# A change to a kernel

A Trainium2 kernel in raw Bass. Each change is traced through the code before it is run; then its result is given, and at the end why.

## The inputs

From the reference program:

~~~python
kernel_name = 'mk_flamingo_gated_d1_seqx_r8_e6acc1'
~~~

The reference program's inputs, by name, type and shape:

~~~text
x: float32 [16, 56, 128]
ctx_1024: float32 [16, 1500, 128]
mask_BxS2_bf1: bool [16, 1500]
g_xattn: float32 [1]
g_ffn: float32 [1]
L0_xattn_ln1_s: float32 [128]
L0_xattn_ln1_b: float32 [128]
L0_xattn_lnc_s: float32 [128]
L0_xattn_lnc_b: float32 [128]
L0_xattn_Wq: float32 [128, 1024]
L0_xattn_Wkv: float32 [128, 2048]
L0_xattn_null_kv: float32 [2, 64]
L0_xattn_Wo: float32 [1024, 128]
L0_xattn_lno_s: float32 [128]
L0_xattn_lno_b: float32 [128]
L0_ffn_wr: float32 [128, 8]
L0_ffn_br: float32 [8]
L0_ffn_w1: float32 [8, 128, 512]
L0_ffn_b1: float32 [8, 512]
L0_ffn_w2: float32 [8, 512, 128]
L0_ffn_b2: float32 [8, 128]
~~~

## The kernel

This version passes the check below. Parts that the changes do not touch are left out, as marked.

~~~python
import concourse.bass as bass
from concourse import mybir
from contextlib import ExitStack
def gated_cross_attention_moe_kernel(nc, x, ctx, mask, cols, rows, Wq, Wkv, Wo, wr, w1, b1, w2, b2,
                                     ident_f32, ident_f16, out):
    fp32, fp16 = mybir.dt.float32, mybir.dt.float16
    ALU = mybir.AluOpType
    ACT = mybir.ActivationFunctionType
    AX = mybir.AxisListType.X
    B, NQ, D = x.shape
    NKEY = ctx.shape[1]
    INNER = Wq.shape[1]
    H = 16
    DH = INNER // H
    NP = H // 2
    E, _, F = w1.shape
    FC = F // 128
    NC = 12
    CK = NKEY // NC
    R = H * NQ
    HR = R // 2
    RT = R // 128
    KC = NC // 3
    KB = KC * CK
    NMX = 3 * RT
    TT = 2 * NQ
    NT = B // 2
    NTOK = B * NQ
    GT = NT // 2
    NG = 2
    GTOK = GT * TT
    HC = NC // 2
    ZC = 8
    PB = 4
    ATT_SCALE = float(H) ** -0.5
    W_SCALE = 64.0
    SHIFT = 10 * 0.6931471805599453
    MASKED = 60000.0
    MASK_BIAS = 1.0e37
# ... lines 40 to 42 left out
    r_dram = nc.dram_tensor("r_scratch", (2, R), fp32, kind="Internal").ap()
    es = ExitStack()
    with es:
        def sb(name, shape, dt=fp32):
            return es.enter_context(nc.sbuf_tensor(name, shape, dt))
        def sem(name):
            return es.enter_context(nc.semaphore(name))
# ... lines 50 to 56 left out
        qh = sb("qh", [D, 2, R], fp16)
        ql = sb("ql", [D, 2, R], fp16)
        PP = sb("PP", [128, 2, PB, R], fp16)
# ... lines 60 to 91 left out
        T = sb("T", [D, D])
# ... lines 93 to 102 left out
        M = early[:, 0:H * D].rearrange("p (h d) -> p h d", d=D)
        Wq_s = early[:, 0:INNER]
        Wkv_s = early[:, INNER:3 * INNER]
        NH = 2 * FC * GTOK
# ... lines 107 to 141 left out
        S = es.enter_context(nc.psum_tensor("S", [128, 4, 512], fp32))
        A = es.enter_context(nc.psum_tensor("A", [128, 2, 512], fp32))
        X = es.enter_context(nc.psum_tensor("X", [128, 2, 512], fp32))
# ... lines 145 to 187 left out
        xt_copied = sem("xt_copied")
        sim_done = sem("sim_done")
        hi_done = sem("hi_done")
        e_done = sem("e_done")
        lo_done = sem("lo_done")
# ... lines 193 to 196 left out
        q_ready = sem("q_ready")
        qhi_done = sem("qhi_done")
        qlo_done = sem("qlo_done")
        null_done = sem("null_done")
        mx_ready = sem("mx_ready")
# ... lines 202 to 230 left out
        moe_fin = sem("moe_fin")
        h_ready = sem("h_ready")
        gh_done = sem("gh_done")
        gf_done = sem("gf_done")
        gl_done = sem("gl_done")
        ye_ready = sem("ye_ready")
        ye_done = sem("ye_done")
        fin_done = sem("fin_done")
        class Chain:
            def __init__(self, s, wait_ge):
                self.sem, self.wait_ge, self.base, self.n = s, wait_ge, 0, 0
            def wait(self):
                self.wait_ge(self.sem, self.base + self.n)
            def link(self, ins):
                ins.then_inc(self.sem, 1)
                self.n += 1
                self.wait()
        def waiter(eng, gate):
            def wait_ge(s, value):
                eng.wait_ge(s, value)
                if not isinstance(value, int):
                    eng.sem_inc(gate, 1)
            return wait_ge
        def ahead(b, c):
            return (b, c + 2) if c + 2 < NC else (b + 1, c + 2 - NC)
        Y_PE, Y_DVE, X1_DVE, XT_PE, XT_ACT = 9, 13, 22, 24, 29
        EXPERTS_SPLIT = {0: (0, 1), 1: (2, 3), B - 2: (4, 5), B - 1: (6, 7)}
        EXPERTS_LOADED = {0: (2, 3), 1: (4, 5), B - 2: (6, 7)}
        def flags(b):
            return dict(main=b >= 0, prep=b + 1 < B, znext=b + 2 < B, load=b + 3 < B,
                        tail=b >= 1, b_ge2=b >= 2, y=b >= 2 and b % 2 == 0, t0y=b >= 3 and b % 2 == 1,
                        prev=b >= 0, wexp=EXPERTS_SPLIT.get(b, ()), wload=EXPERTS_LOADED.get(b, ()),
                        group=b == B - 1)
        MAXIMA = {0: (0, 1, 2), 1: (3, 4, 5), 2: (6, 7), 3: (8, 9, 10), 4: (11, 12), 5: (13, 14, 15), 6: (16, 17),
                  7: (18, 19, 20)}
        STATS = {8: range(0, 4), 9: range(4, 8), 11: range(8, 12)}
        STEADY = [flags(4), flags(5)]
        for f_ in STEADY:
            f_["load"] = True
        def iterate(eng, body, last):
            for b in (-1, 0, 1):
                body(b, b % 2, flags(b))
            with eng.Fori(2, last - 1, 2) as i:
                body(i, 0, STEADY[0])
                body(i + 1, 1, STEADY[1])
            for b in range(last, B):
                body(b, b % 2, flags(b))
        block = es.enter_context(nc.Block())
        @block.sync
        def _(sp):
            sp.dma_start(x_s[:, :, :], x_v).then_inc(ld_x, 16)
            sp.dma_start(Wq_s, Wq).then_inc(ld_wq, 16)
            sp.dma_start(raw[:, 0], ctx_v[0]).then_inc(ld_ctx[0], 16)
            sp.dma_start(Wkv_s[:, 0:INNER], Wkv[:, 0:INNER]).then_inc(ld_wk, 16)
            with nc.allow_non_contiguous_dma("the mask's 12-byte runs"):
                sp.dma_start(mask_s[:, :, :], mask.rearrange("b (p c) -> p b c", c=NC)).then_inc(ld_m, 16)
            sp.dma_start(Wkv_s[:, INNER:2 * INNER], Wkv[:, INNER:2 * INNER]).then_inc(ld_wv, 16)
            sp.dma_start(raw[:, 1], ctx_v[1]).then_inc(ld_ctx[1], 16)
            sp.dma_start(Wo_s[:, :, :], Wo.rearrange("(t p) n -> p t n", p=128)).then_inc(ld_wo, 16)
            sp.dma_start(rows_s[:, :], rows.partition_broadcast(TT)).then_inc(ld_f, 16)
            for dst, src in ((wr_s[:, :], wr), (b1_s[:, :], b1.rearrange("e (f p) -> (e f) p", p=128)),
                             (b2_s[:, :], b2)):
                sp.dma_start(dst, src).then_inc(ld_f, 16)
            def load_expert(e):
                if e >= 2:
                    sp.wait_ge(wsplit, e - 1)
                sp.dma_start(wst[:, e % 2, 0, :], w1[e]).then_inc(ld_we[e % 2], 16)
                sp.dma_start(wst[:, e % 2, 1, :].rearrange("p (f d) -> p f d", d=D),
                             w2[e].rearrange("(f p) d -> p f d", p=128)).then_inc(ld_we[e % 2], 16)
# ... lines 300 to 302 left out
            def move_null(n, p):
                wait_ge(null_done, 2 * n + 2)
                sp.dma_start(mx4[:, p, 3, :], nullrow[0:1, :].rearrange("o (r t) -> o r t", t=RT)).then_inc(null_in, 16)
            def turn(p, half):
                cs = slice(0, ZC) if half == 0 else slice(ZC, NC)
                for z, zT, landed in ((z_hi, zTh, zth_in), (z_lo, zTl, ztl_in)):
                    sp.dma_start_transpose(zT[:, p, cs, :],
                                           z[:, p, cs, :].rearrange("p c d -> p (c d)")).then_inc(landed[p][half], 16)
            def body(b, p, f):
                if f["tail"]:
                    wait_ge(a_copied, b)
                    if f["b_ge2"]:
                        wait_ge(tot_done, b - 1)
                    sp.dma_start(S7[:, :], Af[0:1, :].rearrange("o (r t) -> o r t", t=RT)).then_inc(s7_in, 16)
                if f["load"]:
                    wait_ge(zc_done, b + 2)
                    wait_ge(stats_done, b + 2)
                    sp.dma_start(raw[:, 1 - p], ctx_v[b + 3]).then_inc(ld_ctx[1 - p], 16)
                if f["prep"] and f["main"]:
                    wait_ge(split2_done, b + 2)
                    turn(1 - p, 1)
                if f["tail"]:
                    wait_ge(r_done, b)
                    sp.dma_start(r_dram[0, :].rearrange("(r t) -> r t", t=RT), R7[:, :]).then_inc(r_out, 16)
                    wait_ge(r_out, 16 * b)
                    if f["b_ge2"]:
                        wait_ge(an_done, b - 1)
                    sp.dma_start(Rb[:, :], r_dram[0:1, :].partition_broadcast(128)).then_inc(rb_in, 16)
                if f["znext"]:
                    if f["main"]:
                        wait_ge(sim_done, NC * b + NC)
                    wait_ge(split1_done, b + 3)
                    turn(p, 0)
                    if f["main"]:
                        wait_ge(t7_done, b + 1)
                    move_null(b + 2, p)
                for e in f["wload"]:
                    load_expert(e)
# ... lines 341 to 360 left out
        def _(pool):
            wait_ge = waiter(pool, pool_gate)
            ch = Chain(pool_step, wait_ge)
            def ln_small(s, m, r, t1, t2, eps, done=None, gain=1.0):
                n = m.shape[1]
                ch.link(pool.tensor_tensor(t1, s[:, :, 1], s[:, :, 4], ALU.add))
                ch.link(pool.tensor_scalar(m, t1, 0.5, 0.0, ALU.mult, ALU.add))
                ch.link(pool.tensor_tensor(t1, s[:, :, 1], s[:, :, 4], ALU.subtract))
                ch.link(pool.tensor_tensor(t2, t1, t1, ALU.mult))
                ch.link(pool.tensor_scalar(t1, t2, D / 4.0, float(D) * eps, ALU.mult, ALU.add))
                ch.link(pool.tensor_tensor(t2, s[:, :, 2], s[:, :, 5], ALU.add))
                ch.link(pool.tensor_tensor(t2, t1, t2, ALU.add))
                ch.link(pool.tensor_scalar(t1, t2, gain / D, 0.0, ALU.mult, ALU.add))
                ins = pool.tensor_tensor(r, t1, mhalf[0:m.shape[0], 0:n], ALU.pow)
                ins.then_inc(done, 1) if done else ch.link(ins)
            def wide(v):
                return v.unsqueeze(2).broadcast_to([CK, NC, D])
            def znorm():
                ln_small(st[:, :, :], mu[:, :], rs[:, :], tmp1[:, :], tmp2[:, :], 1e-6)
            def centre(p):
                ins = pool.tensor_tensor(zf[:, :, :], raw[:, p], wide(mu[:, :]), ALU.subtract)
                ins.then_inc(zc_done, 1)
                return ins
            def scale():
                ch.link(pool.tensor_tensor(zf[:, :, :], zf[:, :, :], wide(rs[:, :]), ALU.mult))
            def split(n, p, c0, done, hi_done=None):
                c1 = NC if c0 else ZC
                cols = mcol[:, n, c0:c1] if isinstance(n, int) else \
                    mcol[:, :, :].rearrange("p b c -> p (b c)")[:, bass.ds(n * NC + c0, c1 - c0)]
                ch.link(pool.tensor_copy(zh[:, p, c0:c1, 0], cols))
                hi, lo, z = zh[:, p, c0:c1, 1:D], zl[:, p, c0:c1, 1:D], zf[:, c0:c1, 1:D]
                ins = pool.tensor_scalar(hi, z, 1.0, 0.0, ALU.mult, ALU.add)
                if hi_done:
                    ins.then_inc(hi_done, 1)
                    wait_ge(hi_done, n + 1)
                else:
                    ch.link(ins)
                pool.tensor_tensor(lo, z, hi, ALU.subtract).then_inc(done, 1)
            def normalise(u):
                ch.link(pool.tensor_tensor(An[:, :, :], Af[:, :].rearrange("d (h n) -> d h n", n=NQ),
                                           Rb[:, :].rearrange("d (h n) -> d h n", n=NQ), ALU.mult))
                ch.link(pool.tensor_scalar(Anh[:, :, u, :], An[:, :, :], 1.0, 0.0, ALU.mult, ALU.add))
                pool.tensor_tensor(Anl[:, :, u, :], An[:, :, :], Anh[:, :, u, :], ALU.subtract).then_inc(an_done, 1)
            def total(n, p):
                wait_ge(s7_in, 16 * (n + 1))
                wait_ge(p0_done, n + 1)
                if not (isinstance(n, int) and n < 1):
                    wait_ge(r_done, n)
                pool.tensor_tensor(tot7[:, :], S7[:, :], P07[:, p, :], ALU.add).then_inc(tot_done, 1)
            def null_exponent(n, p):
                wait_ge(mneg_done, n + 1)
                if not (isinstance(n, int) and n < 1):
                    wait_ge(p0_done, n)
                pool.tensor_tensor(t7[:, :], mneg[:, :], mx4[:, p, 3, :], ALU.add).then_inc(t7_done, 1)
            def split_expert(e):
                w = wst[:, e % 2]
                pool.wait_ge(ld_we[e % 2], 32 * (e // 2 + 1))
                ch.link(pool.tensor_scalar(w, w, W_SCALE, 0.0, ALU.mult, ALU.add))
                ch.link(pool.tensor_scalar(wh[:, e], w, 1.0, 0.0, ALU.mult, ALU.add))
                pool.tensor_tensor(wl[:, e], w, wh[:, e], ALU.subtract).then_inc(wsplit, 1)
# ... lines 421 to 432 left out
            def ln_tiles(i, eps, n, gain=1.0):
                pool.wait_ge(x8_stats, i + 1)
                ln_small(st8[:, 0:n, :], mu8[:, 0:n], rs8[:, 0:n], t81[:, 0:n], t82[:, 0:n], eps, x8_small, gain)
# ... lines 436 to 439 left out
            def halves(i, cs):
                pool.wait_ge(xt_copied, i + 1)
                ch.link(pool.tensor_scalar(xTh[:, cs], xT[:, cs], 1.0, 0.0, ALU.mult, ALU.add))
                pool.tensor_tensor(xTl[:, cs], xT[:, cs], xTh[:, cs], ALU.subtract).then_inc(xhl_done, 1)
# ... lines 444 to 449 left out
            def body(b, p, f):
                if f["prep"] and f["main"]:
                    if f["tail"]:
                        wait_ge(pv_done, NC * b)
                        wait_ge(e_done, NC * b)
                    split(b + 1, 1 - p, ZC, split2_done, split2h_done)
                    rows = mbias[:, b + 1, :] if isinstance(b, int) else \
                        mbias[:, :, :].rearrange("p b c -> p (b c)")[:, bass.ds((b + 1) * NC, NC)]
                    pool.tensor_copy(mb[:, 1 - p, :], rows).then_inc(mb_done, 1)
                if f["znext"]:
                    wait_ge(stats_done, b + 3)
                    znorm()
                if f["tail"]:
                    total(b - 1, 1 - p)
                if f["znext"]:
                    wait_ge(split2_done, b + 2)
                    centre(p)
                    wait_ge(zc_done, b + 3)
                    scale()
                if f["group"]:
                    ln_tiles(1, 1e-6, GT)
                    ln_tiles(2, 1e-5, GT)
                if f["tail"]:
                    wait_ge(rb_in, 16 * b)
                    if f["b_ge2"] and p == 1:
                        wait_ge(y_ready, b - 1)
                    normalise(1 - p)
                if f["prep"] and f["main"]:
                    null_exponent(b + 1, 1 - p)
                if f["znext"]:
                    if f["main"]:
                        wait_ge(pv_done, NC * b + ZC)
                    split(b + 2, p, 0, split1_done)
                for e in f["wexp"]:
                    split_expert(e)
            LN_STEPS = 9
            PER = 1 + LN_STEPS + 1 + 2 + 2
# ... lines 487 to 511 left out
            def tiles(v):
                return v.unsqueeze(2).broadcast_to([TT, GT, D])
            def features(v):
                return v.unsqueeze(1).broadcast_to([TT, GT, D])
# ... lines 516 to 528 left out
        def _(act):
# ... lines 530 to 532 left out
            for s in range(6):
                dst = (WqT, WkT, WvT)[s // 2]
                act.wait_ge(wt_ready, s + 1)
                act.activation(dst[:, 4 * (s % 2):4 * (s % 2) + 4, :].rearrange("p t d -> p (t d)"),
                               X[:, s % 2, :], ACT.Copy,
                               scale=ATT_SCALE * W_SCALE if s < 2 else 1.0).then_inc(wt_copied, 1)
            def xt_copy(i, scale, bias):
                act.wait_ge(xt_ready, i + 1)
                act.activation(xT[:, (i % 2) * GTOK:(i % 2 + 1) * GTOK], (A[:, i] if i < 2 else X[:, 1])[:, 0:GTOK],
                               ACT.Identity, scale=scale, bias=bias).then_inc(xt_copied, 1)
            act.wait_ge(ld_cols, 16)
            xt_copy(0, ln1_s, ln1_b)
            xt_copy(1, ln1_s, ln1_b)
            for s in range(4):
                h0 = 8 * (s // 2) + s % 2
                act.wait_ge(g_ready, s + 1)
                act.activation(Gh[:, h0:h0 + 7:2, :], S[:, s, :].rearrange("p (t d) -> p t d", d=D),
                               ACT.Copy).then_inc(ghi_done, 1)
            def scores_of(c):
                return S[0:CK, 2 * (c % 2):2 * (c % 2) + 2, 0:HR]
            def exps(b, c, p):
                s = scores_of(c)
                act.wait_ge(sim_done, NC * b + c + 1)
                if not (isinstance(b, int) and NC * b + c < PB):
                    act.wait_ge(pv_done, NC * b + c + 1 - PB)
                if c == 0:
                    act.wait_ge(mb_done, b + 1)
                act.activation(s, s, ACT.Exp, bias=mb[:, p, c:c + 1]).then_inc(e_done, 1)
            def exps_hi(b, c):
                act.wait_ge(e_done, NC * b + c + 1)
                act.activation(Ph[:, c % PB, :].rearrange("p (a r) -> p a r", a=2), scores_of(c),
                               ACT.Copy).then_inc(hi_done, 1)
            def value_copy(k):
                h0 = 8 * (k // 2) + k % 2
                act.wait_ge(m_ready, k + 1)
                act.activation(M[:, h0:h0 + 7:2, :], A[:, k % 2, :].rearrange("p (t d) -> p t d", d=D),
                               ACT.Copy, scale=W_SCALE).then_inc(m_copied, 1)
            def queries(n, p, j):
                query_hi(n, p, j, X[:, j, 0:HR])
                if j == 0:
                    act.wait_ge(null_in, 16 * n)
                null_scores(j, X[0:1, j, 0:HR])
            def query_hi(n, p, j, bank):
                act.wait_ge(q_ready, 2 * n + j + 1)
                act.activation(qh[:, p, j * HR:(j + 1) * HR], bank, ACT.Identity,
                               scale=rowmask[:, 0:1], bias=rowbias[:, 0:1]).then_inc(qhi_done, 1)
            def queries_hi(n, p):
                for j in range(2):
                    query_hi(n, p, j, X[:, j, 0:HR])
            def queries_null(n):
                act.wait_ge(null_in, 16 * n)
                act.wait_ge(qlo_done, 2 * n + 2)
                act.activation(nullrow[0:1, :].rearrange("o (a r) -> o a r", a=2), X[0:1, :, 0:HR], ACT.Identity,
                               scale=1.0 / W_SCALE, bias=rowbias[0:1, 0:1]).then_inc(null_done, 2)
            def null_scores(j, row):
                act.activation(nullrow[0:1, j * HR:(j + 1) * HR], row, ACT.Identity,
                               scale=1.0 / W_SCALE, bias=rowbias[0:1, 0:1]).then_inc(null_done, 1)
            def body(b, p, f):
                nb, np_ = b + 1, 1 - p
                for c in range(NC):
                    exp_slot = (f["main"] and c + 2 < NC) or (f["prep"] and c + 2 >= NC)
                    shifts_early = c == 9 and f["prep"] and f["main"]
                    if c == 10 and f["znext"] and f["main"]:
                        queries_hi(b + 2, p)
                    if c == 11 and not f["main"]:
                        queries(b + 2, p, 1)
                    if exp_slot:
                        exps(*ahead(b, c), p if c + 2 < NC else np_)
                    if shifts_early:
                        shifts(nb, np_)
                    if exp_slot:
                        exps_hi(*ahead(b, c))
                    if c == 10 and f["znext"] and f["main"]:
                        queries_null(b + 2)
                    if c == 9 and not f["main"]:
                        shifts(nb, np_)
                    if c == 10 and not f["main"]:
                        act.wait_ge(nv_ready, 1)
                        act.activation(NVb[:, :], A[0:TT, 0, 0:D], ACT.Copy).then_inc(m_copied, 1)
                        act.wait_ge(b1_ready, 1)
                        act.activation(b1T[:, :], A[:, 1, 0:E * FC], ACT.Copy).then_inc(b1_copied, 1)
                    if c == 10 and not f["main"]:
                        queries(b + 2, p, 0)
                    if c == 2 and f["main"]:
                        null_weight(b, p)
                    if c == NC - 1 and f["main"] and f["prep"]:
                        a_copy(b, f["tail"])
                    if f["group"] and c == 9:
                        xt_copy(2, 1.0, 0.0)
            def shifts(nb, np_):
                act.wait_ge(mt_ready, nb + 1)
                act.activation(qh[0:1, np_, :].rearrange("o (r t) -> o r t", t=RT),
                               X[0:1, :, :].rearrange("o a r -> o (a r)")[:, 0:R]
                               .rearrange("o (t r) -> o r t", t=RT), ACT.Copy).then_inc(slot_done, 1)
            def null_weight(b, p):
                act.wait_ge(t7_done, b + 1)
                act.activation(P07[:, p, :], t7[:, :], ACT.Exp, bias=shift0[:, 0:1]).then_inc(p0_done, 1)
            def a_copy(b, b_ge1):
                act.wait_ge(pv_done, NC * b + NC)
                if b_ge1:
                    act.wait_ge(an_done, b)
                act.activation(Af[:, :].rearrange("d (a r) -> d a r", a=2), A[:, :, 0:HR],
                               ACT.Copy).then_inc(a_copied, 1)
            value_copy(0)
            for j in range(2):
                query_hi(0, 0, j, S[:, 2 + j, 0:HR])
            for j in range(2):
                null_scores(j, S[0:1, 2 + j, 0:HR])
            for k in range(1, 4):
                value_copy(k)
            act.wait_ge(ld_f, 16 * 4)
            act.activation(gates, gates, ACT.Tanh).then_inc(tanh_done, 1)
            body(-1, 1, flags(-1))
            for b in (0, 1):
                body(b, b % 2, flags(b))
            with act.Fori(2, B - 3, 2) as i:
                body(i, 0, STEADY[0])
                body(i + 1, 1, STEADY[1])
            body(B - 2, 0, flags(B - 2))
            body(B - 1, 1, flags(B - 1))
            def hidden(g):
                n, f = divmod(g, FC)
                s = S[:, g % 4, 0:GTOK]
                act.wait_ge(h_ready, g + 1)
                act.activation(s, s, ACT.Gelu, scale=1.0 / W_SCALE,
                               bias=b1T[:, FC * (n % E) + f:FC * (n % E) + f + 1]).then_inc(gf_done, 1)
                act.wait_ge(gf_done, g + 1)
                if n >= 2:
                    act.wait_ge(ye_ready, GT * (n - 1))
                act.activation(gh[:, n % 2, f, :], s, ACT.Copy).then_inc(gh_done, 1)
            def one_hot_copy(g):
                act.wait_ge(ohT_ready, g + 1)
                act.activation(onehT[:, g * GT:(g + 1) * GT, :].rearrange("e t n -> e (t n)"), X[0:E, 1, 0:GTOK],
                               ACT.Copy).then_inc(ohT_copied, 1)
            def bias2_copy(g):
                act.wait_ge(b2_ready, g + 1)
                if g:
                    act.wait_ge(moe_fin, g)
                act.activation(b2s[:, :, :].rearrange("p t d -> p (t d)"), X[0:TT, 1, :],
                               ACT.Copy).then_inc(b2_copied, 1)
# ... lines 673 to 685 left out
        def _(dve):
            ch = Chain(dve_step, dve.wait_ge)
            def stats(dst, src, n, done):
                for c in range(n):
                    ins = dve.bn_stats(dst[:, c, :], src[:, c, :])
                ins.then_inc(done, 1)
            def wide8(v, n=NT):
                return v.unsqueeze(2).broadcast_to([TT, n, D])
            def wide12(v):
                return v.unsqueeze(2).broadcast_to([CK, NC, D])
            def apply_norm(i, dst, src, n, done):
                dve.wait_ge(x8_small, i + 1)
                ch.link(dve.tensor_tensor(dst, src, wide8(mu8[:, 0:n], n), ALU.subtract))
                ins = dve.tensor_tensor(dst, dst, wide8(rs8[:, 0:n], n), ALU.mult)
                ch.link(ins) if done is None else ins.then_inc(done, 1)
            def build_t():
                dve.wait_ge(const_ready, 1)
                dve.wait_ge(ld_cols, 16)
                dve.wait_ge(ld_idf, 16)
                ch.link(dve.tensor_scalar(T[:, :], idf[:, :], lnc_s, None, ALU.mult))
                ch.link(dve.tensor_scalar(T[0:1, :], T[0:1, :], 0.0, lnc_s[0:1, :], ALU.mult, ALU.subtract))
                ch.link(dve.tensor_copy(T[:, 0:1], lnc_b))
                dve.tensor_copy(nvrep[:, :], nv_c.broadcast_to([128, TT])).then_inc(t_ready, 1)
            def mask_columns():
                dve.wait_ge(ld_m, 16)
                ch.link(dve.tensor_copy(maskf[:, :, :], mask_s[:, :, :]))
                ch.link(dve.tensor_scalar(mbias[:, :, :], maskf[:, :, :], 1.0, MASK_BIAS, ALU.subtract, ALU.mult))
                ch.link(dve.tensor_scalar(mbias[:, :, :], mbias[:, :, :], SHIFT - 2.0, None, ALU.add))
                dve.tensor_scalar(mcol[:, :, :], maskf[:, :, :], 1.0 - MASKED, MASKED, ALU.mult,
                                  ALU.add).then_inc(mask_ready, 1)
            def g_low(s):
                h0 = 8 * (s // 2) + s % 2
                dve.wait_ge(ghi_done, s + 1)
                dve.tensor_tensor(Gl[:, h0:h0 + 7:2, :], S[:, s, :].rearrange("p (t d) -> p t d", d=D),
                                  Gh[:, h0:h0 + 7:2, :], ALU.subtract).then_inc(glo_done, 1)
            def halves():
                dve.wait_ge(xt_copied, 3)
                ch.link(dve.tensor_copy(xTh[:, 0:GTOK], xT[:, 0:GTOK]))
                dve.tensor_tensor(xTl[:, 0:GTOK], xT[:, 0:GTOK], xTh[:, 0:GTOK], ALU.subtract).then_inc(xhl_done, 1)
# ... lines 725 to 777 left out
            def tokens():
                ts = slice(0, GT)
                dve.wait_ge(x8_small, 3)
                ch.link(dve.tensor_tensor(xn[:, ts, :], x_s[:, ts, :], wide8(mu8[:, 0:GT], GT), ALU.subtract))
                dve.tensor_tensor(xn[:, ts, :], xn[:, ts, :], wide8(rs8[:, 0:GT], GT), ALU.mult).then_inc(xt_in, 1)
            def route(g):
                ts = slice(g * GT, (g + 1) * GT)
                scg, eq, oh = sc[:, ts, :], eqm[:, ts, :], oneh[:, ts, :]
                erow_w = erow[:, :].unsqueeze(1).broadcast_to([TT, GT, E])
                dve.wait_ge(sc_ready, g + 1)
                dve.tensor_tensor(scg, X[0:TT, 1, 0:GT * E].rearrange("p (t e) -> p t e", e=E),
                                  br_r.unsqueeze(1).broadcast_to([TT, GT, E]), ALU.add).then_inc(sc_copied, 1)
                dve.wait_ge(sc_copied, g + 1)
                ch.link(dve.reduce_max(scm[:, ts], scg, AX))
                ch.link(dve.tensor_tensor(eq, scg, scm[:, ts].unsqueeze(2).broadcast_to([TT, GT, E]), ALU.is_equal))
                ch.link(dve.tensor_tensor(eq, eq, erow_w, ALU.mult))
                ch.link(dve.tensor_reduce(esel[:, ts], eq, AX, ALU.min))
                ch.link(dve.tensor_tensor(oh, erow_w, esel[:, ts].unsqueeze(2).broadcast_to([TT, GT, E]), ALU.is_equal))
                dve.tensor_scalar(onehs[:, ts, :], oh, 1.0 / W_SCALE, None, ALU.mult).then_inc(oneh_done, 1)
            def sub(b, c):
                k = c % PB
                dve.wait_ge(hi_done, NC * b + c + 1)
                dve.tensor_tensor(Pl[:, k, :].rearrange("p (a r) -> p a r", a=2),
                                  S[0:CK, 2 * (c % 2):2 * (c % 2) + 2, 0:HR],
                                  Ph[:, k, :].rearrange("p (a r) -> p a r", a=2), ALU.subtract).then_inc(lo_done, 1)
            def reciprocals(b):
                dve.wait_ge(tot_done, b + 1)
                dve.reciprocal(R7[:, :], tot7[:, :]).then_inc(r_done, 1)
            def take_y(b, bank):
                dve.wait_ge(y_ready, b)
                dst = y_s[:, :, :].rearrange("p t d -> p (t d)")
                lo_ = (b - 2) * (D // 2)
                v = dst[:, lo_:lo_ + D] if isinstance(b, int) else dst[:, bass.ds(lo_, D)]
                dve.scalar_tensor_tensor(v, X[0:TT, bank, 0:D], 1.0 / W_SCALE, NVb[:, :], ALU.mult,
                                         ALU.add).then_inc(y_done, 2)
            def queries(n, p, j, banks=X, early=False):
                if early:
                    dve.wait_ge(null_done, 2 * n + j + 1)
                else:
                    dve.wait_ge(qhi_done, 2 * n + j + 1)
                dve.scalar_tensor_tensor(ql[:, p, j * HR:(j + 1) * HR], banks[:, j, 0:HR], rowmask[:, 0:1],
                                         qh[:, p, j * HR:(j + 1) * HR], ALU.mult,
                                         ALU.subtract).then_inc(qlo_done, 1)
            def a_copy(b, b_ge1):
                dve.wait_ge(pv_done, NC * b + NC)
                if b_ge1:
                    dve.wait_ge(an_done, b)
                dve.tensor_copy(Af[:, :].rearrange("d (a r) -> d a r", a=2), A[:, :, 0:HR]).then_inc(a_copied, 1)
            def context_stats(n, p, ks, ld_value):
                if ks[0] == 0:
                    dve.wait_ge(zc_done, n)
                    dve.wait_ge(ld_ctx[p], ld_value)
                for k in ks:
                    ins = dve.bn_stats(st[:, k, :], raw[:, p, k, :])
                if ks[-1] == NC - 1:
                    ins.then_inc(stats_done, 1)
            def reduce(nb, np_, j):
                dve.wait_ge(mx_ready, NMX * nb + j + 1)
                dve.reduce_max(mx4[:, np_].rearrange("q k t -> q (k t)")[:, j:j + 1], X[:, j % 2, 0:KB],
                               AX).then_inc(mx_red, 1)
            def body(b, p, f):
                nb, np_ = b + 1, 1 - p
                for c in range(NC):
                    if f["prep"]:
                        for j in MAXIMA.get(c, ())[:2]:
                            reduce(nb, np_, j)
                    if c == 8 and f["prep"]:
                        dve.wait_ge(mx_red, NMX * (nb + 1))
                        dve.wait_ge(null_in, 16 * (nb + 1))
                        if f["prev"]:
                            dve.wait_ge(t7_done, nb)
                        dve.tensor_reduce(mneg[:, :], mx4[:, np_].rearrange("q k t -> q t k"), AX, ALU.max,
                                          negate=True).then_inc(mneg_done, 1)
                    if c == 10 and f["znext"] and f["main"]:
                        queries(b + 2, p, 0)
                        queries(b + 2, p, 1)
                    if c == 11 and not f["main"]:
                        queries(b + 2, p, 1, early=True)
                    if c in STATS and f["load"]:
                        context_stats(b + 3, 1 - p, STATS[c], 16 * ((b - p) // 2 + 2 + p) if isinstance(b, int)
                                      else (b - p) * 8 + 32 + 16 * p)
                    if (f["main"] and c + 2 < NC) or (f["prep"] and c + 2 >= NC):
                        sub(*ahead(b, c))
                    if c == 10 and not f["main"]:
                        queries(b + 2, p, 0, early=True)
                    if f["prep"]:
                        for j in MAXIMA.get(c, ())[2:]:
                            reduce(nb, np_, j)
                    if f["group"]:
                        if c == 0:
                            dve.wait_ge(y_done, NT)
                            stats(st8, y_s[:, 0:GT, :], GT, x8_stats)
                        if 2 <= c <= 4:
                            residual(2 * (c - 2))
                            residual(2 * (c - 2) + 1)
                        if c == 7:
                            tokens()
                        if c == 9:
                            halves()
                        if c == 11:
                            route(0)
                    if c == 4 and f["tail"]:
                        reciprocals(b - 1)
                    if c == NC - 1 and f["y"]:
                        take_y(b, 0)
            queries(0, 0, 0, S[:, 2:4, :], early=True)
            queries(0, 0, 1, S[:, 2:4, :], early=True)
            for b in (-1, 0, 1):
                body(b, b % 2, flags(b))
            n0 = ch.n
            with dve.Fori(2, B - 5, 2) as i:
                body(i, 0, STEADY[0])
                body(i + 1, 1, STEADY[1])
                assert ch.n == n0
            for b in range(B - 4, B):
                body(b, b % 2, flags(b))
            YB = [A[0:TT, 0, 0:D], A[0:TT, 1, 0:D], X[0:TT, 0, 0:D]]
            def gather(n, t):
                k, e = GT * n + t, n % E
                tile = (n // E) * GT + t
                dve.wait_ge(ye_ready, k + 1)
                if e == 0:
                    dve.tensor_scalar(moe[:, tile, :], YB[k % 3], onehs[:, tile, e:e + 1], None,
                                      ALU.mult).then_inc(ye_done, 1)
                else:
                    dve.wait_ge(ye_done, k - GT + 1)
                    dve.scalar_tensor_tensor(moe[:, tile, :], YB[k % 3], onehs[:, tile, e:e + 1], moe[:, tile, :],
                                             ALU.mult, ALU.add).then_inc(ye_done, 1)
            def low(g):
                n, f = divmod(g, FC)
                dve.wait_ge(gh_done, g + 1)
                dve.tensor_tensor(gl[n % 2][:, f, :], S[:, g % 4, 0:GTOK], gh[:, n % 2, f, :],
                                  ALU.subtract).then_inc(gl_done, 1)
            def finish(g):
                ts = slice(g * GT, (g + 1) * GT)
                dve.wait_ge(ye_done, GT * E * (g + 1))
                dve.wait_ge(b2_copied, g + 1)
                dve.tensor_tensor(moe[:, ts, :], moe[:, ts, :], b2s[:, :, :], ALU.add).then_inc(moe_fin, 1)
                dve.wait_ge(moe_fin, g + 1)
                dve.scalar_tensor_tensor(xn[:, ts, :], moe[:, ts, :], gates[:, 1:2], x_s[:, ts, :], ALU.mult,
                                         ALU.add).then_inc(fin_done, 1)
            for g in range(NG * E * FC):
                if g == 2:
                    a_copy(B - 1, True)
                low(g)
                if g >= FC:
# ... lines 924 to 941 left out
        def _(pe):
# ... lines 943 to 945 left out
            for s in range(6):
# ... lines 947 to 953 left out
                for i in range(4):
                    t = 4 * (s % 2) + i
                    o = X[:, s % 2, i * D:(i + 1) * D]
                    if s < 2:
                        ins = pe.transpose(o, Wq_s[:, t * 128:(t + 1) * 128], idf[:, :])
                    else:
                        w0 = (s // 2 - 1) * INNER + t * 128
                        ins = mm(o, Wkv_s[:, w0:w0 + 128], T[:, :], start=True, stop=True)
                ins.then_inc(wt_ready, 1)
            def head_product(s, i, lhs, rhs, bank):
                h = 8 * (s // 2) + s % 2 + 2 * i
                r0 = DH * (h % 2)
                return mm(bank[:, i * D:(i + 1) * D], lhs[r0:r0 + DH, h // 2, :], rhs[r0:r0 + DH, h // 2, :],
                          start=True, stop=True)
            def transpose_tokens(i, t0, bank):
                pe.wait_ge(xt_in, i + 1)
                for t in range(GT):
                    ins = pe.transpose(bank[:, t * TT:(t + 1) * TT], xn[:, t0 + t, :], idf[0:TT, 0:TT])
                ins.then_inc(xt_ready, 1)
# ... lines 973 to 980 left out
            def value_step(k):
                if k < 16:
                    s, i = divmod(k, 4)
                    if i == 0:
                        pe.wait_ge(*((xt_copied, s + 1) if s < 2 else (m_copied, s - 1)))
                    ins = head_product(s, i, WvT, Wo_s, A[:, s % 2, :])
                    if i == 3:
                        ins.then_inc(m_ready, 1)
                elif k < 16 + NP:
                    t = k - 16
                    if t == 0:
                        pe.wait_ge(m_copied, 3)
                    ins = mm(A[0:TT, 0, 0:D], nvrep[:, :], Wo_s[:, t, :], start=(t == 0), stop=(t == NP - 1))
                    if t == NP - 1:
                        ins.then_inc(nv_ready, 1)
                else:
                    pe.wait_ge(ld_f, 16 * 4)
                    pe.wait_ge(m_copied, 4)
                    pe.transpose(A[:, 1, 0:E * FC], b1_s[:, :], idf[0:E * FC, 0:E * FC]).then_inc(b1_ready, 1)
            def turned(n, p):
                return 16 * ((n - p) // 2 + 1) if isinstance(n, int) else (n - p) * 8 + 16
            def sim(b, c, p):
                if c == 0:
                    pe.wait_ge(slot_done, b + 1)
                    pe.wait_ge(qlo_done, 2 * b + 2)
                    for half in range(2):
                        pe.wait_ge(zth_in[p][half], turned(b, p))
                        pe.wait_ge(ztl_in[p][half], turned(b, p))
                if not (isinstance(b, int) and NC * b + c < 2):
                    pe.wait_ge(lo_done, NC * b + c - 1)
                for n, (z, q) in enumerate(((zTh, qh), (zTh, ql), (zTl, qh))):
                    for a in range(2):
                        ins = mm(S[:, 2 * (c % 2) + a, 0:HR], z[:, p, c, :], q[:, p, a * HR:(a + 1) * HR],
                                 start=(n == 0), stop=(n == 2))
                ins.then_inc(sim_done, 1)
            def pv(b, c, p, b_ge1, half):
                if c == 0 and half == 0:
                    if b_ge1:
                        pe.wait_ge(a_copied, b)
                    else:
                        pe.wait_ge(m_copied, 5)
                        pe.wait_ge(m_split, 1)
                        pe.wait_ge(b1_copied, 1)
                k, n = c % PB, 0
                if half == 0:
                    pe.wait_ge(hi_done, NC * b + c + 1)
                for z, q, a in ((zh, Ph, 0), (zh, Ph, 1), (zl, Ph, 0), (zl, Ph, 1), (zh, Pl, 0), (zh, Pl, 1)):
                    if n // 3 == half:
                        if n == 4:
                            pe.wait_ge(lo_done, NC * b + c + 1)
                        ins = mm(A[:, a, 0:HR], z[:, p, c, :], q[:, k, a * HR:(a + 1) * HR],
                                 start=(c == 0 and n < 2), stop=(c == NC - 1 and n >= 4))
                    n += 1
                if half == 1:
                    ins.then_inc(pv_done, 1)
            def queries(n, p, j, n_ge1, banks=X):
                if n_ge1 and j == 0:
                    pe.wait_ge(slot_done, n)
                xh, xl = (v[:, n * NQ:(n + 1) * NQ] if isinstance(n, int) else v[:, bass.ds(n * NQ, NQ)]
                          for v in (xTh, xTl))
                for i in range(H // 2):
                    h = j * (H // 2) + i
                    o = banks[:, j, i * NQ:(i + 1) * NQ]
                    mm(o, Gh[:, h, :], xh, start=True, stop=False)
                    mm(o, Gh[:, h, :], xl, start=False, stop=False)
                    ins = mm(o, Gl[:, h, :], xh, start=False, stop=True)
                ins.then_inc(q_ready, 1)
            def aux(b, p, c, part, f):
                nb, np_ = b + 1, 1 - p
                if part < len(MAXIMA.get(c, ())):
                    j = MAXIMA[c][part]
                    blk, t = divmod(j, RT)
                    if j == 0:
                        pe.wait_ge(zth_in[np_][0], turned(nb, np_))
                        if f["t0y"]:
                            pe.wait_ge(y_done, b - 1)
                        if f["main"]:
                            pe.wait_ge(qlo_done, 2 * nb + 2)
                            pe.wait_ge(null_done, 2 * nb + 2)
                        else:
                            pe.wait_ge(qhi_done, 2)
                    if j >= 2:
                        pe.wait_ge(mx_red, NMX * nb + j - 1)
                    if j == 2 * RT:
                        pe.wait_ge(zth_in[np_][1], turned(nb, np_))
                    mm(X[:, j % 2, 0:KB].rearrange("p (c k) -> p c k", k=CK), qh[:, np_, t:R:RT],
                       zTh[:, np_, blk * KC:(blk + 1) * KC, 0:CK], start=True, stop=True).then_inc(mx_ready, 1)
                    if not f["main"] and j % 2:
                        value_step(4 + j // 2)
                if c == 8 and not f["main"] and part == 1:
                    value_step(14)
                    value_step(15)
                if c == 8 and part == 2:
                    pe.wait_ge(mneg_done, nb + 1)
                    for t in range(RT):
                        ins = mm(X[0:1, t // 4, (t % 4) * 128:(t % 4 + 1) * 128], mneg[:, t:t + 1], idh[:, :],
                                 start=True, stop=True)
                    ins.then_inc(mt_ready, 1)
                    if not f["main"]:
                        for k in range(16, 17 + NP):
                            value_step(k)
                if c == (9 if f["main"] else 10) and part == 2 and f["znext"]:
                    queries(b + 2, p, 0, True)
                    queries(b + 2, p, 1, True)
            def project(b, bank):
                pe.wait_ge(an_done, b)
                for h in range(H):
                    ah, al = (v[:, h, :, :].rearrange("d u n -> d (u n)") for v in (Anh, Anl))
                    y = X[0:TT, bank, 0:D]
                    mm(y, ah, Mh[:, h, :], start=(h == 0), stop=False)
                    mm(y, ah, Ml[:, h, :], start=False, stop=False)
                    ins = mm(y, al, Mh[:, h, :], start=False, stop=(h == H - 1))
                ins.then_inc(y_ready, 2)
            def body(b, p, f):
                for c in range(NC):
                    scores = f["main"] if c + 2 < NC else f["prep"]
                    if c == 10 and f["main"]:
                        pv(b, c, p, f["tail"], 0)
                        pv(b, c, p, f["tail"], 1)
                    experts = f["group"] and c == NC - 1
                    if experts:
                        route(0)
                        pv(b, c, p, f["tail"], 0)
                        up(0)
                        up(1)
                        pv(b, c, p, f["tail"], 1)
                    if scores:
                        sim(*ahead(b, c), p if c + 2 < NC else 1 - p)
                    for part in range(3):
                        if f["prep"]:
                            aux(b, p, c, part, f)
                        if f["main"] and c != 10 and not experts and part < 2:
                            pv(b, c, p, f["tail"], part)
                    if f["group"] and c == 9:
                        transpose_tokens(1, 0, X[:, 1])
                    if experts:
                        up(2)
                        up(3)
                    if c == NC - 1 and f["y"]:
                        if f["znext"]:
                            pe.wait_ge(qlo_done, 2 * b + 5)
                            pe.wait_ge(null_done, 2 * b + 6)
                        else:
                            pe.wait_ge(slot_done, b + 2)
                        project(b, 0)
            def route(g):
                pe.wait_ge(xt_copied, g + 3)
                for t in range(GT):
                    tile = g * GT + t
                    ins = mm(X[0:TT, 1, t * E:(t + 1) * E], xT[:, tile * TT:(tile + 1) * TT], wr_s[:, :],
                             start=True, stop=True)
                ins.then_inc(sc_ready, 1)
            def one_hot(g):
                pe.wait_ge(oneh_done, g + 1)
                for t in range(GT):
                    ins = pe.transpose(X[0:E, 1, t * TT:(t + 1) * TT], oneh[:, g * GT + t, :], idf[0:TT, 0:TT])
                ins.then_inc(ohT_ready, 1)
            def bias2(g):
                pe.wait_ge(ohT_copied, g + 1)
                for t in range(GT):
                    ins = mm(X[0:TT, 1, t * D:(t + 1) * D], onehT[:, g * GT + t, :], b2_s[:, :],
                             start=True, stop=True)
                ins.then_inc(b2_ready, 1)
            def up(g):
                n, f = divmod(g, FC)
                e = n % E
                if g < 4:
                    pe.wait_ge(lo_done, NC * B - 1 + g // 2)
                else:
                    pe.wait_ge(gl_done, g - 3)
                if f == 0:
                    pe.wait_ge(wsplit, e + 1)
                    pe.wait_ge(xhl_done, 3 + n // E)
                xs = slice((n // E) * GTOK, (n // E + 1) * GTOK)
                for i, (w, xx) in enumerate(((wh, xTh), (wh, xTl), (wl, xTh))):
                    ins = mm(S[:, g % 4, 0:GTOK], w[:, e, 0, f * 128:(f + 1) * 128], xx[:, xs],
                             start=(i == 0), stop=(i == 2))
                ins.then_inc(h_ready, 1)
            YB = [A[0:TT, 0, 0:D], A[0:TT, 1, 0:D], X[0:TT, 0, 0:D]]
# ... lines 1160 to 1186 left out
            LEAD = FC + 1
# ... lines 1188 to 1208 left out
_INS = ['Wq', 'Wkv', 'Wo', 'wr', 'w1', 'b1', 'w2', 'b2']
def kernel(**inputs):
# ... lines 1211 to 1216 left out
    def give(name, a):
        arrays[name] = a
        args.append(nc.dram_tensor(name, a.shape, _mybir.dt.from_np(a.dtype), kind="ExternalInput").ap())
# ... lines 1220 to 1223 left out
    give("cols_dram", _np.stack([inputs["L0_xattn_lnc_s"], inputs["L0_xattn_lnc_b"], inputs["L0_xattn_ln1_s"],
                                 inputs["L0_xattn_ln1_b"], _np.tile(nk, 2), _np.tile(nv, 2)], axis=1))
    give("rows_dram", _np.concatenate([inputs["L0_xattn_lno_s"], inputs["L0_xattn_lno_b"], inputs["L0_ffn_br"],
                                       inputs["g_xattn"], inputs["g_ffn"]])[None, :])
    for name in _INS:
        full = ("L0_xattn_" if name[0] == "W" else "L0_ffn_") + name
        give(f"in_{name}_dram", _np.ascontiguousarray(inputs[full]))
    give("ident_f32_dram", _np.eye(128, dtype=_np.float32))
    give("ident_f16_dram", _np.eye(128, dtype=_np.float16))
    args.append(nc.dram_tensor("out_dram", (16, 56, 128), _mybir.dt.float32, kind="ExternalOutput").ap())
# ... lines 1234 to 1237 left out
~~~

## The check

Each version is built for the chip and then run in the instruction-level simulator with its race detector on. The run must end, and the outputs must be finite and agree with the reference within bounds. A version can fail by a data race, a semaphore race, a deadlock, NaN or inf, wrong values, a read of memory that it has not written, or a refusal by the build. The simulator fills memory that was never written with NaN and refuses most reads of bytes that still belong to an earlier tile.

## Change 1, to the kernel above

~~~diff
--- before.py
+++ after.py
@@ -261,9 +261,7 @@
                         tail=b >= 1, b_ge2=b >= 2, y=b >= 2 and b % 2 == 0, t0y=b >= 3 and b % 2 == 1,
                         prev=b >= 0, wexp=EXPERTS_SPLIT.get(b, ()), wload=EXPERTS_LOADED.get(b, ()),
                         group=b == B - 1)
-        MAXIMA = {0: (0, 1, 2), 1: (3, 4, 5), 2: (6, 7), 3: (8, 9, 10), 4: (11, 12), 5: (13, 14, 15), 6: (16, 17),
-                  7: (18, 19, 20)}
-        STATS = {8: range(0, 4), 9: range(4, 8), 11: range(8, 12)}
+        STATS = {7: range(0, HC), 8: range(HC, NC)}
         STEADY = [flags(4), flags(5)]
         for f_ in STEADY:
             f_["load"] = True
@@ -576,9 +574,6 @@
                 act.wait_ge(q_ready, 2 * n + j + 1)
                 act.activation(qh[:, p, j * HR:(j + 1) * HR], bank, ACT.Identity,
                                scale=rowmask[:, 0:1], bias=rowbias[:, 0:1]).then_inc(qhi_done, 1)
-            def queries_hi(n, p):
-                for j in range(2):
-                    query_hi(n, p, j, X[:, j, 0:HR])
             def queries_null(n):
                 act.wait_ge(null_in, 16 * n)
                 act.wait_ge(qlo_done, 2 * n + 2)
@@ -591,21 +586,22 @@
                 nb, np_ = b + 1, 1 - p
                 for c in range(NC):
                     exp_slot = (f["main"] and c + 2 < NC) or (f["prep"] and c + 2 >= NC)
-                    shifts_early = c == 9 and f["prep"] and f["main"]
-                    if c == 10 and f["znext"] and f["main"]:
-                        queries_hi(b + 2, p)
                     if c == 11 and not f["main"]:
                         queries(b + 2, p, 1)
                     if exp_slot:
                         exps(*ahead(b, c), p if c + 2 < NC else np_)
-                    if shifts_early:
-                        shifts(nb, np_)
+                    if c == NC - 1 and f["main"] and f["prep"]:
+                        a_copy(b, f["tail"])
                     if exp_slot:
                         exps_hi(*ahead(b, c))
+                    if c == 7 and f["prep"]:
+                        shifts(nb, np_)
+                    if c == 9 and f["znext"] and f["main"]:
+                        act.wait_ge(sim_done, NC * b + NC)
+                        query_hi(b + 2, p, 0, X[:, 0, 0:HR])
+                        query_hi(b + 2, p, 1, X[:, 1, 0:HR])
                     if c == 10 and f["znext"] and f["main"]:
                         queries_null(b + 2)
-                    if c == 9 and not f["main"]:
-                        shifts(nb, np_)
                     if c == 10 and not f["main"]:
                         act.wait_ge(nv_ready, 1)
                         act.activation(NVb[:, :], A[0:TT, 0, 0:D], ACT.Copy).then_inc(m_copied, 1)
@@ -615,8 +611,6 @@
                         queries(b + 2, p, 0)
                     if c == 2 and f["main"]:
                         null_weight(b, p)
-                    if c == NC - 1 and f["main"] and f["prep"]:
-                        a_copy(b, f["tail"])
                     if f["group"] and c == 9:
                         xt_copy(2, 1.0, 0.0)
             def shifts(nb, np_):
@@ -815,6 +809,8 @@
                     dve.wait_ge(null_done, 2 * n + j + 1)
                 else:
                     dve.wait_ge(qhi_done, 2 * n + j + 1)
+                low_half(n, p, j, banks)
+            def low_half(n, p, j, banks):
                 dve.scalar_tensor_tensor(ql[:, p, j * HR:(j + 1) * HR], banks[:, j, 0:HR], rowmask[:, 0:1],
                                          qh[:, p, j * HR:(j + 1) * HR], ALU.mult,
                                          ALU.subtract).then_inc(qlo_done, 1)
@@ -839,9 +835,9 @@
                 nb, np_ = b + 1, 1 - p
                 for c in range(NC):
                     if f["prep"]:
-                        for j in MAXIMA.get(c, ())[:2]:
+                        for j in range(3 * c, min(3 * c + 3, NMX)):
                             reduce(nb, np_, j)
-                    if c == 8 and f["prep"]:
+                    if c == 6 and f["prep"]:
                         dve.wait_ge(mx_red, NMX * (nb + 1))
                         dve.wait_ge(null_in, 16 * (nb + 1))
                         if f["prev"]:
@@ -860,9 +856,6 @@
                         sub(*ahead(b, c))
                     if c == 10 and not f["main"]:
                         queries(b + 2, p, 0, early=True)
-                    if f["prep"]:
-                        for j in MAXIMA.get(c, ())[2:]:
-                            reduce(nb, np_, j)
                     if f["group"]:
                         if c == 0:
                             dve.wait_ge(y_done, NT)
@@ -1047,8 +1040,8 @@
                 ins.then_inc(q_ready, 1)
             def aux(b, p, c, part, f):
                 nb, np_ = b + 1, 1 - p
-                if part < len(MAXIMA.get(c, ())):
-                    j = MAXIMA[c][part]
+                if c < 7:
+                    j = 3 * c + part
                     blk, t = divmod(j, RT)
                     if j == 0:
                         pe.wait_ge(zth_in[np_][0], turned(nb, np_))
@@ -1067,10 +1060,10 @@
                        zTh[:, np_, blk * KC:(blk + 1) * KC, 0:CK], start=True, stop=True).then_inc(mx_ready, 1)
                     if not f["main"] and j % 2:
                         value_step(4 + j // 2)
-                if c == 8 and not f["main"] and part == 1:
+                if c == 7 and not f["main"] and part == 0:
                     value_step(14)
                     value_step(15)
-                if c == 8 and part == 2:
+                if c == 7 and part == 1:
                     pe.wait_ge(mneg_done, nb + 1)
                     for t in range(RT):
                         ins = mm(X[0:1, t // 4, (t % 4) * 128:(t % 4 + 1) * 128], mneg[:, t:t + 1], idh[:, :],
@@ -1079,7 +1072,7 @@
                     if not f["main"]:
                         for k in range(16, 17 + NP):
                             value_step(k)
-                if c == (9 if f["main"] else 10) and part == 2 and f["znext"]:
+                if c == (8 if f["main"] else 10) and part == 2 and f["znext"]:
                     queries(b + 2, p, 0, True)
                     queries(b + 2, p, 1, True)
             def project(b, bank):
@@ -1094,9 +1087,6 @@
             def body(b, p, f):
                 for c in range(NC):
                     scores = f["main"] if c + 2 < NC else f["prep"]
-                    if c == 10 and f["main"]:
-                        pv(b, c, p, f["tail"], 0)
-                        pv(b, c, p, f["tail"], 1)
                     experts = f["group"] and c == NC - 1
                     if experts:
                         route(0)
@@ -1109,7 +1099,7 @@
                     for part in range(3):
                         if f["prep"]:
                             aux(b, p, c, part, f)
-                        if f["main"] and c != 10 and not experts and part < 2:
+                        if f["main"] and not experts and part < 2:
                             pv(b, c, p, f["tail"], part)
                     if f["group"] and c == 9:
                         transpose_tokens(1, 0, X[:, 1])
@@ -1118,7 +1108,6 @@
                         up(3)
                     if c == NC - 1 and f["y"]:
                         if f["znext"]:
-                            pe.wait_ge(qlo_done, 2 * b + 5)
                             pe.wait_ge(null_done, 2 * b + 6)
                         else:
                             pe.wait_ge(slot_done, b + 2)
~~~

### Trace

1. The hunks, in order.
   - Tables: `MAXIMA` goes; `STATS` becomes `{7: range(0, HC), 8: range(HC, NC)}` (`st`, `raw`, `stats_done`).
   - ACT: `queries_hi` goes.
   - ACT body: `a_copy` moves between `exps` and `exps_hi` at c=11 (`A`, `Af`). `shifts` moves from c=9 to c=7 (X row 0, `qh` row 0, `slot_done`). The two `query_hi` calls move from c=10 to c=9 behind a new `sim_done` wait (X banks 0 and 1, `qh[:, p]`, `qhi_done`).
   - DVE: `low_half` is split out. Reduces become three per c, and `mneg` moves from c=8 to c=6.
   - PE `aux`: j = 3c+part for c<7; value steps 14 and 15 go to c=7 part 0; the `mneg` transpose goes to c=7 part 1; main `queries` goes to c=8.
   - PE body: `pv(b, 10)` falls back to after `sim`. `project` loses the `qlo_done` wait.

2. Shapes. The output is (16, 56, 128), so B=16, NQ=56, R=896, HR=448, RT=7, NMX=21. For c=0..6, `j = 3 * c + part` runs 0..20 once each. DVE's `range(3*c, min(3*c+3, NMX))` gives the same j in the same order and is empty from c=7. All printed uses of `MAXIMA` are gone. `low_half` is defined before any call of `queries` runs, so the name resolves.

3. Can the maxima's ping-pong stall? At j≥2 PE waits `NMX * nb + j - 1`, that is, reduce j-2 done. At c=0, PE does sim(b,2), j=0, half of pv(b,0), j=1, the other half, j=2. DVE needs j=0..2 before sub(b,2). pv(b,0) needs hi and lo of chunk 0, made by ACT and DVE at c=10 of the previous body, so no circle. j=14 now falls at c=4 part 2 and waits for `zth_in[np_][1]`. SP's `turn(1-p, 1)` needs `split2_done`, whose pool waits are `pv_done` and `e_done` at NC*b, both from earlier bodies. SP's r_done wait comes after that turn, so reciprocals at DVE c=4, behind j=14, close no cycle.

4. `mneg` at c=6. It waits `mx_red` 21(nb+1), reached by DVE's own reduces 18..20 just before. For b >= 0, `null_in` 16(nb+1) belongs to `move_null(b+1)` from SP's body b-1. `t7_done` nb is pool's null_exponent(b), also from body b-1, so the previous reader of `mneg` there is finished. PE's previous reader of `mneg` preceded this body's max matmuls on its in-order queue, and DVE has waited for those. PE at c=7 part 1 overwrites X row 0 only after `mneg_done`, hence after all maxima were read from X.

5. `shifts` at ACT c=7 waits `mt_ready` nb+1. Before it come exps(9) and exps_hi(9), which need sim(9), at the head of PE c=7, and pv(5). Neither waits on shifts. Its write of `qh[0:1, np_]` follows every max matmul on `qh[:, np_]`, since those lead to `mneg` and then `mt_ready`. DVE's reading of the same `qh` in `queries(b+1)` came earlier on DVE than `mneg`. sim(nb,0) waits `slot_done` nb+1. Ordered both ways.

6. Body -1. j odd calls value steps 4..13 (j=19 gives 13). Steps 14 and 15 follow at c=7 part 0, before the `mneg_done` wait; step 15 raises `m_ready` to 4. ACT's value_copy(1..3) precede its body and need just that. Steps 16 onward follow at part 1: `m_copied` 3, and 4 for the b1 transpose, come from copies already released. ACT then runs shifts at c=7. PE's queries(1) at c=10 waits `slot_done` 1. This closes.

7. The moved queries: is `qh[:, p]` overwritten while sim(b) reads it? PE at c=8 part 2 waits `slot_done` b+2, which shifts(b+1) supplies at ACT c=7; that same wait protects X row 0. ACT at c=9 then has `act.wait_ge(sim_done, NC * b + NC)`, which sim(b,11), the first work of PE c=9, meets. For b=0 that is 12, for b=4 it is 60, for b=13 it is 168. sim(b,11) needs sub(b,9), on DVE at c=7, and nothing from ACT c=9. DVE's `ql[:, p]` write waits `qhi_done`, which follows that wait, so sim's reads of `ql` are covered too.

8. X banks under these readers. DVE reads bank 0 after `qhi_done` 2n+1 while ACT may read bank 1: different banks, which the Trainium skill's PSUM page allows. DVE reads bank 1 only after 2n+2. `queries_null` reads row 0 of both banks only after `qlo_done` 2n+2. No same-bank overlap.

9. Does removing `pe.wait_ge(qlo_done, 2 * b + 5)` free bank 0 too soon for `project`? With n=b+2, ACT waits `qlo_done` 2b+6 and only then raises `null_done` by 2, to 2b+6. The remaining `pe.wait_ge(null_done, 2 * b + 6)` therefore implies the stronger DVE count as well as ACT's read. For b=4: `qlo_done` 14 precedes `null_done` 14. For b=14, `znext` is false and `slot_done` 16 is used, unchanged.

10. sim(b+1,0) before pv(b,10). It needs `slot_done` b+2 (ACT c=7), `qlo_done` 2b+4 (previous body), both turns, and `lo_done` 12b+11, that is, sub(b,10) on DVE at c=8. None requires pv(b,10). exps(b+1,0) needs pv(b,8) only. S banks 0 and 1 are free after sub(b,10).

11. `a_copy` ahead of exps_hi(b+1,1). It waits `pv_done` 12b+12, so PE must finish pv(b,11) without that exps_hi. PE at c=11 runs sim(b+1,1), needing sub(b,11) from DVE c=9, then pv(b,11), needing hi and lo of (b,11), both finished at c=9. `an_done` b is pool's normalise(b-1), which depends on reciprocals at DVE c=4 and, for odd b >= 3, on the previous body's projection. No cycle. exps_hi still waits on `e_done`, and `A` is released to the next pv through `a_copied`.

12. Statistics at c=7 and 8. The first range starts at 0, so `zc_done` b+3 and `ld_ctx` are waited for; the second ends at 11 and increments once. Pool's centre in body b needs `stats_done` b+3 from DVE body b-1, `split2_done`, and total(b-1), none of which needs DVE beyond c=7. SP's load needs `zc_done` and `stats_done` b+2. For b=-1 the target is `zc_done` 2 and `ld_ctx[0]` 32, the load of context 2. `st` is read by znorm before centre, so its overwrite is safe.

13. The last body has no `prep`: aux, shifts and ACT's a_copy are skipped. pv(15,10) merely runs by halves, and the expert path at c=11 is unchanged. Some of its code (residual, down) is left out, but the moved lines do not enter it.

14. Weighing. Nothing traced leaves an access unordered or a wait unmet, and no new operand form or storage appears. The riskiest new access is ACT's early write of `qh[:, p]` at c=9; `act.wait_ge(sim_done, NC * b + NC)` closes it. The thinned wait before `project` is closed by `null_done` through `queries_null`. The forecast is a pass.

Verdict before the run: it passes the check (chance of passing: 88 in 100).

### Result

The version passed the check. It also gave the right result on a Trainium2 chip.

## Why change 1 passed

A near version failed with a data race:

~~~text
RaceCondition: Single-core race (core 0)
WRITE(qh) without proper synchronization with prior op READ(qh) which is PE instruction #394, but this WRITE is only synchronized with PE instructions through #369.
Prior Instruction I-3762 :  PE Matmult wait:S[lo_done]>=10 out=[dt.float32@S_set+1024:[[2048, 128], [1, 448]]] in=[dt.float16@qh_set:[[1792, 128], [1, 448]], dt.float16@zTh_set+1408:[[3072, 128], [1, 128]]] start_tensor_calc=True stop_tensor_calc=False tile_size=(128, 128) tile_position=(0, 0) 
[cut]
~~~

From that version to this one (the hunks that bear on the fault; 4 others are left out):

~~~diff
--- before.py
+++ after.py
@@ -591,12 +591,15 @@
                     if exp_slot:
                         exps(*ahead(b, c), p if c + 2 < NC else np_)
+                    if c == NC - 1 and f["main"] and f["prep"]:
+                        a_copy(b, f["tail"])
                     if exp_slot:
                         exps_hi(*ahead(b, c))
                     if c == 7 and f["prep"]:
                         shifts(nb, np_)
-                    if c == 8 and f["znext"] and f["main"]:
+                    if c == 9 and f["znext"] and f["main"]:
+                        act.wait_ge(sim_done, NC * b + NC)
                         query_hi(b + 2, p, 0, X[:, 0, 0:HR])
                         query_hi(b + 2, p, 1, X[:, 1, 0:HR])
-                    if c == 9 and f["znext"] and f["main"]:
+                    if c == 10 and f["znext"] and f["main"]:
                         queries_null(b + 2)
                     if c == 10 and not f["main"]:
~~~

The change issues batch b+2's queries, which refill `qh[:, p]`, before batch b's last scores have read that half. PE issues `queries(b + 2, ...)` at c=8, but `sim(b,11)` only at the head of c=9. ACT's `q_ready` wait therefore does not cover that last read. In this version, `act.wait_ge(sim_done, NC * b + NC)` stands before both `query_hi` calls. At b=0 that is 12, raised by the last matmul of `sim(0,11)`. The `exps(b,11)` issued earlier in the same c=9 slot already waits for the same count, so moving the block from c=8 to c=9 orders it too.

The near version had the block at c=8, without the wait. There the latest score wait on ACT is that of `exps(b,10)`. The message's reader waits `lo_done` >= 10, reads `zTh_set+1408` (11·128) and writes `S_set+1024` (bank 2). That is the first matmul of `sim(0,11)`, PE #394. The writer is not printed; it is likely `query_hi(2, 0, 0, ...)`, ordered only through #369, likely the matmul that raises `q_ready`.

The deciding rule, from the code and the message, is that a wait on an earlier PE instruction does not order a write after a later PE read.

The trace in hindsight. The forecast was right. Step 7 decided it: it asked whether `qh[:, p]` is overwritten under `sim(b)` and closed that with the `sim_done` wait, with 12, 60 and 168 recounted correctly. It did not note that `exps(b,11)` already imposes the same count at c=9.

Step 10, "exps(b+1,0) needs pv(b,8) only", is false as worded: it also waits `sim_done` 12b+13 and, because c is 0, `mb_done` b+2. Neither depends on pv(b,10), so the conclusion stands. Step 4's "also from body b-1" holds only for b >= 1: body -1 has no `main` and so does not call `null_exponent`, and at b=0 the `t7_done` count must come from lines left out.

The pass settles for the check the early `a_copy` of step 11 and the removed `qlo_done` wait of step 9. Step 13 set aside left-out lines and rested nothing on them.

To carry over. When a refill of a double-buffered operand moves earlier in a software pipeline, find the last matmul that reads the old contents and check that the writer's wait covers that matmul, not merely the one that produced the new data.
